# A change to a kernel

A Trainium2 kernel in raw Bass for eight cores. Each change is traced through the code before it is run; then its result is given, and at the end why.

## The inputs

From the reference program:

~~~python
kernel_name = 'mk_hybrid_d1_jaxref_1024_caf3f5'
~~~

The reference program's inputs, by name, type and shape, before any split over the cores:

~~~text
L0_attn_a_x: float32 [8, 4096, 1024]
L0_attn_a_proj_q: float32 [8, 1024, 128]
L0_attn_a_proj_k: float32 [1024, 128]
L0_attn_a_proj_v: float32 [1024, 128]
L0_attn_a_proj_o: float32 [8, 1024, 128]
L0_attn_b_Wk: float32 [1024, 1024]
L0_attn_b_bk: float32 [1024]
L0_attn_b_Wv: float32 [1024, 1024]
L0_attn_b_bv: float32 [1024]
L0_attn_b_ln_g: float32 [1024]
L0_attn_b_ln_b: float32 [1024]
L0_attn_b_Wo: float32 [1024, 1024]
L0_attn_b_bo: float32 [1024]
L0_ffn_w_gate: int32 [3072, 1024]
L0_ffn_w_up: int32 [3072, 1024]
L0_ffn_w_down: int32 [1024, 3072]
~~~

## The kernel

This version passes the check below. Parts that the changes do not touch are left out, as marked.

~~~python
import numpy as np
from contextlib import ExitStack
import concourse.bass as bass
import concourse.mybir as mybir
from concourse.bass_utils import run_bass_kernel_spmd
F32 = mybir.dt.float32
BF16 = mybir.dt.bfloat16
I32 = mybir.dt.int32
AF = mybir.ActivationFunctionType
ALU = mybir.AluOpType
AX = mybir.AxisListType
S, D, HID, NH, DK = 4096, 1024, 3072, 8, 128
NT = S // 128
NQ = 8
EPS = 1e-5
S127 = float(np.float32(1.0 / 127.0))
QUAT_BOUND = [
    (0, [(1, 0, 0), (-1, 1, 1), (-1, 2, 2), (-1, 3, 3)]),
    (1, [(1, 0, 1), (1, 1, 0), (1, 2, 3), (-1, 3, 2)]),
    (2, [(1, 0, 2), (-1, 1, 3), (1, 2, 0), (1, 3, 1)]),
    (3, [(1, 0, 3), (1, 1, 2), (-1, 2, 1), (1, 3, 0)]),
]
QUAT_RETR = [
# ... lines 24 to 27 left out
]
QORDER = [(0, 0, 0), (0, 1, 0), (1, 0, 0), (1, 1, 0), (0, 1, 1), (1, 1, 1), (0, 2, 0), (1, 2, 0),
          (0, 2, 1), (1, 2, 1), (0, 3, 0), (1, 3, 0), (0, 3, 1), (1, 3, 1)]
SLOTS = 19
QHEADS = {6: (0,), 8: (1,), 10: (2,), 12: (3,), 14: (4, 5), 16: (6, 7)}
NB0 = 10
HM = 7
class Slots:
    def __init__(self, sems):
        self.sems, self.n, self.at = sems, [0] * len(sems), {}
    def count(self, key, i):
        self.n[i] += 16
        self.at[key] = (self.sems[i], self.n[i])
        return self.sems[i]
    def wait(self, E, key):
        E.wait_ge(*self.at[key])
def build():
    nc = bass.Bass("TRN2", target_bir_lowering=False, dynamic_dma_scratch_size=16384)
    dx0 = nc.dram_tensor("x0", [S, D], F32, kind="ExternalInput")
    dpq = nc.dram_tensor("pq", [128, NH * 1024], F32, kind="ExternalInput")
    dpk = nc.dram_tensor("pk", [128, 1024], F32, kind="ExternalInput")
    dpv = nc.dram_tensor("pv", [128, 1024], F32, kind="ExternalInput")
    dpo = nc.dram_tensor("po", [128, NH * 1024], F32, kind="ExternalInput")
    dWk = nc.dram_tensor("Wk", [128, 8 * D], F32, kind="ExternalInput")
    dbk = nc.dram_tensor("bk", [1, D], F32, kind="ExternalInput")
    dWv = nc.dram_tensor("Wv", [128, 8 * D], F32, kind="ExternalInput")
    dbv = nc.dram_tensor("bv", [1, D], F32, kind="ExternalInput")
    dlng = nc.dram_tensor("lng", [128, 8], F32, kind="ExternalInput")
    dlnb = nc.dram_tensor("lnb", [128, 8], F32, kind="ExternalInput")
    dWo = nc.dram_tensor("Wo", [128, 8 * D], F32, kind="ExternalInput")
    dbo = nc.dram_tensor("bo", [1, D], F32, kind="ExternalInput")
    dwgu = nc.dram_tensor("wgu", [128, 48 * 1024], I32, kind="ExternalInput")
    dwd = nc.dram_tensor("wd", [128, 24 * 1024], I32, kind="ExternalInput")
    dy = nc.dram_tensor("y", [S, D], F32, kind="ExternalOutput")
    dx1 = nc.dram_tensor("x1s", [S, D], F32)
    dx2 = nc.dram_tensor("x2s", [S, D], F32)
    dx3 = nc.dram_tensor("x3s", [S, D], F32)
    dwgu16 = nc.dram_tensor("wgu16", [128, 48 * 1024], BF16)
    dwd16 = nc.dram_tensor("wd16", [128, 24 * 1024], BF16)
    with ExitStack() as g:
        T = lambda *a: g.enter_context(nc.sbuf_tensor(*a))
        sem = lambda name: g.enter_context(nc.semaphore(name))
# ... lines 70 to 74 left out
        cast = Slots([sem("w_cast0"), sem("w_cast1")])
        NCAST = 18
        def stage_a():
            with ExitStack() as aw:
                TA = lambda *a: aw.enter_context(nc.sbuf_tensor(*a))
# ... lines 80 to 85 left out
                poT = TA("poT", [128, NH * 1024], BF16)
                Q_all = [TA(f"Q_all{i}", [128, NH * 512], BF16) for i in range(2)]
                O_st = [TA(f"O_st{i}", [128, NH * 512], BF16) for i in range(2)]
                NPT = 8
                PT = [TA(f"PT{i}", [128, 1024], BF16) for i in range(NPT)]
                NXB = 6
                xb = [TA(f"xa{i}", [128, D], F32) for i in range(NXB)]
                xn = [TA(f"xna{i}", [128, D], BF16) for i in range(3)]
                bns = [TA(f"bnsa{i}", [128, 12], F32) for i in range(2)]
                mv = TA("mva", [128, 2 * NT], F32)
                rstd = TA("rstda", [128, NT], F32)
                nmr = TA("nmra", [128, NT], F32)
                sq = TA("sq", [128, 512], BF16)
                tot = TA("tot", [32, 512], F32)
                rec = TA("rec", [32, 512], F32)
                ones2d = TA("ones2d", [128, 128], BF16)
# ... lines 102 to 108 left out
                PA = lambda n, w: aw.enter_context(nc.psum_tensor(n, [128, w], F32))
# ... lines 110 to 113 left out
                const_ok = sem("a_const")
                pos_ok = sem("a_pos")
                pkv_ok = sem("a_pkv")
                pq_ok = sem("a_pq")
                po_ok = sem("a_po")
                xl = Slots([sem(f"a_xl{i}") for i in range(NXB)])
                xs = Slots([sem(f"a_xs{i}") for i in range(NXB)])
# ... lines 121 to 146 left out
                qk_ok = sem("a_qk")
                exp_ok = sem("a_exp")
                pv_ok = sem("a_pv")
                s_ok = sem("a_s")
                add_ok = sem("a_add")
                rec_ok = sem("a_rec")
                o_ok = sem("a_o")
                y_ok = sem("a_y")
                res_ok = sem("a_res")
                CONSTS = 7
                def xt_out(t):
                    return bass.AP(xT, t * 128, [[8 * S, 128], [S, 8], [1, 128]])
                def sync(E):
                    def xload(t):
                        if t >= NXB:
                            E.wait_ge(ap_ok, t - NXB + 1)
                        E.dma_start(xb[t % NXB][:, :], dx0[t * 128:(t + 1) * 128, :]).then_inc(
                            xl.count(("n", t), t % NXB), 16)
                    for t in range(NXB - 1):
# ... lines 166 to 168 left out
                    for b in range(NQ):
                        for tt in range(4):
                            t = 4 * b + tt
                            if t < NXB:
                                E.wait_ge(ap_ok, NT)
                            else:
                                xs.wait(E, t - NXB)
                            E.dma_start(xb[t % NXB][:, :], dx0[t * 128:(t + 1) * 128, :]).then_inc(
                                xl.count(("r", t), t % NXB), 16)
                        for tt in range(4):
                            t = 4 * b + tt
                            E.wait_ge(res_ok, 2 * t + 2)
                            E.dma_start(dx1[t * 128:(t + 1) * 128, :], xb[t % NXB][:, :]).then_inc(
                                xs.count(t, t % NXB), 16)
                    for t in range(NT - NXB, NT):
                        xs.wait(E, t)
                def gpsimd(E):
                    E.memset(ceps[:, :], EPS).then_inc(const_ok, 1)
                    E.dma_start(pk_sb[:, :], dpk[:, :]).then_inc(pkv_ok, 16)
                    E.dma_start(pv_sb[:, :], dpv[:, :]).then_inc(pkv_ok, 16)
                    E.memset(ones2d[:, :], 1.0).then_inc(const_ok, 1)
                    E.dma_start(pq_sb[:, :], dpq[:, :]).then_inc(pq_ok, 16)
                    E.memset(ones_col[:, :], 1.0).then_inc(const_ok, 1)
                    E.memset(triu[:, :], 0.0).then_inc(const_ok, 1)
                    E.memset(ident[:, :], 1.0).then_inc(const_ok, 1)
                    E.wait_ge(const_ok, 5)
                    E.affine_select(out=ident[:, :], in_=ident[:, :], compare_op=ALU.is_equal, fill=0.0,
                                    base=0, pattern=[[-1, 128]], channel_multiplier=1).then_inc(const_ok, 1)
                    E.affine_select(out=triu[:, :], in_=triu[:, :], compare_op=ALU.is_gt, fill=1.0,
                                    base=0, pattern=[[-1, 128]], channel_multiplier=1).then_inc(const_ok, 1)
                    E.iota(posi[:, :], pattern=[[128, NT]], base=1, channel_multiplier=1).then_inc(pos_ok, 1)
                    def ksquare(b, heads):
                        E.wait_ge(k_ok, b + 1)
                        if b:
                            E.wait_ge(kn_ps, b)
                        if heads:
                            E.wait_ge(qn_ps, heads)
                        E.tensor_tensor(sq[:, :], K_fm[:, b * 512:(b + 1) * 512],
                                        K_fm[:, b * 512:(b + 1) * 512], ALU.mult).then_inc(ksq_ok, 1)
                    def qsquare(n, blocks=NQ):
                        b, h = n // NH, n % NH
                        E.wait_ge(q_ok, n + 1)
                        if n:
                            E.wait_ge(qn_ps, n)
                        E.wait_ge(kn_ps, blocks)
                        src = Q_all[b % 2][:, h * 512:(h + 1) * 512]
                        E.tensor_tensor(sq[:, :], src, src, ALU.mult).then_inc(qsq_ok, 1)
                    heads = 0
                    for u in range(3, SLOTS, 2):
                        for h in QHEADS.get(u - 1, ()):
                            qsquare(h, (u - 3) // 2)
                            heads += 1
                        ksquare((u - 3) // 2, heads)
                    E.dma_start(poT[:, :], dpo[:, :]).then_inc(po_ok, 16)
                    n = 0
                    for src, dst, k in ((dwgu, dwgu16, 12), (dwd, dwd16, 6)):
                        for i in range(k):
                            qsquare(NH + 2 * n)
                            qsquare(NH + 2 * n + 1)
                            if n >= 2:
                                cast.wait(E, n - 2)
                            E.dma_start(dst[:, i * 4096:(i + 1) * 4096],
                                        src[:, i * 4096:(i + 1) * 4096]).then_inc(cast.count(n, n % 2), 16)
                            n += 1
                    for n in range(NH + 2 * NCAST, NQ * NH):
                        qsquare(n)
                def vector(E):
                    def stats(t):
                        xl.wait(E, ("n", t))
                        b = bns[t % 2]
                        if t >= 2:
                            E.wait_ge(mv_ok, t - 1)
                        E.bn_stats(b[:, 0:6], xb[t % NXB][:, 0:512])
                        E.bn_stats(b[:, 6:12], xb[t % NXB][:, 512:1024]).then_inc(bn_ok, 1)
                        E.wait_ge(bn_ok, t + 1)
                        E.bn_aggr(mv[:, 2 * t:2 * t + 2], b[:, :]).then_inc(mv_ok, 1)
                    def negmean(u):
                        E.wait_ge(rstd_ok, u + 1)
                        E.scalar_tensor_tensor(nmr[:, 2 * u:2 * u + 2], mv[:, 4 * u:4 * u + 4:2], -1.0,
                                               rstd[:, 2 * u:2 * u + 2], ALU.mult, ALU.mult).then_inc(nmr_ok, 1)
                    def knorm(b):
                        E.wait_ge(kn_ps, b + 1)
                        E.tensor_reduce(kmax[:, b:b + 1], psF[:, :], AX.X, ALU.max).then_inc(kn_ok, 1)
                    def qout(n, ps):
                        b, h = n // NH, n % NH
                        E.wait_ge(qps_ok, n + 1)
                        if b >= 2:
                            E.wait_ge(qk_ok, 128 * (b - 1))
                        E.tensor_copy(Q_all[b % 2][:, h * 512:(h + 1) * 512], ps[:, :]).then_inc(q_ok, 1)
                    def qnorm(n, ps):
                        E.wait_ge(qn_ps, n + 1)
                        E.wait_ge(mxq_ok, n // NH)
                        E.tensor_reduce(qmax[:, n % NH:n % NH + 1], ps[:, :], AX.X, ALU.max).then_inc(qn_ok, 1)
                    def bound(b):
                        E.wait_ge(qn_ok, NH * (b + 1))
                        E.tensor_reduce(mxq[:, :], qmax[:, :], AX.X, ALU.max).then_inc(mxq_ok, 1)
                        E.wait_ge(mxq_ok, b + 1)
                        E.wait_ge(kn_ok, NQ + 1)
                        E.wait_ge(crt_ok, b)
                        E.tensor_tensor(bnd[:, :], mxq[:, :], mxk[:, :], ALU.mult).then_inc(csq_ok, 1)
                        E.wait_ge(crt_ok, b + 1)
                        if b >= 2:
                            E.wait_ge(exp_ok, 128 * (b - 1))
                        E.tensor_scalar(negc[b % 2][:, :], bnd[:, :], -1.0, None, ALU.mult).then_inc(negc_ok, 1)
                    def sums(n):
                        E.wait_ge(s_ok, 4 * n + 4)
                        E.wait_ge(add_ok, 4 * n)
                        E.tensor_copy(tot[:, :], psS[0:32, :]).then_inc(add_ok, 1)
                        for i in range(1, 4):
                            E.wait_ge(add_ok, 4 * n + i)
                            E.tensor_tensor(tot[:, :], psS[32 * i:32 * i + 32, :], tot[:, :],
                                            ALU.add).then_inc(add_ok, 1)
                        E.wait_ge(add_ok, 4 * n + 4)
                        E.wait_ge(o_ok, 4 * n)
                        E.reciprocal(rec[:, :], tot[:, :]).then_inc(rec_ok, 1)
                    def scale(n, i):
                        b, h = n // NH, n % NH
                        E.wait_ge(pv_ok, n + 1)
                        E.wait_ge(rec_ok, n + 1)
                        if b >= 2:
                            E.wait_ge(y_ok, NH * (b - 1))
                        E.tensor_tensor(O_st[b % 2][32 * i:32 * i + 32, h * 512:(h + 1) * 512],
                                        psO[n % 2][32 * i:32 * i + 32, :], rec[:, :],
                                        ALU.mult).then_inc(o_ok, 1)
                    def yout(n, ps):
                        t, ds = n // 2, n % 2
                        if ds == 0:
                            xl.wait(E, ("r", t))
                        E.wait_ge(y_ok, n + 1)
                        xh = xb[t % NXB][:, ds * 512:ds * 512 + 512]
                        E.tensor_tensor(xh, ps, xh, ALU.add).then_inc(res_ok, 1)
                    E.wait_ge(pos_ok, 1)
                    E.tensor_copy(rpos[:, :], posi[:, :]).then_inc(pos_ok, 1)
                    for u in range(SLOTS):
# ... lines 303 to 312 left out
                        if u >= 4 and u % 2 == 0:
                            knorm((u - 4) // 2)
                    E.wait_ge(kn_ok, NQ)
                    E.tensor_reduce(mxk[:, :], kmax[:, :], AX.X, ALU.max).then_inc(kn_ok, 1)
                    bound(0)
                    for n in range(NQ * NH):
                        b, h = n // NH, n % NH
                        if n >= NH + 1:
                            yout(n - NH - 1, psF[:, :])
# ... lines 322 to 324 left out
                            scale(n - 1, 1)
                        if b + 1 < NQ:
                            qout(n + NH, psF)
                            qnorm(n + NH, psF)
                        if n:
                            scale(n - 1, 2)
                            scale(n - 1, 3)
                        if h == NH - 1 and b + 1 < NQ:
                            bound(b + 1)
                    yout(NQ * NH - NH - 1, psF[:, :])
                    n = NQ * NH - 1
                    sums(n)
                    for i in range(4):
# ... lines 338 to 340 left out
                def scalar(E):
# ... lines 342 to 346 left out
                    def kout(b):
                        E.wait_ge(kps_ok, b + 1)
                        E.activation(K_fm[:, b * 512:(b + 1) * 512], psL[0][:, 0:512], AF.Identity,
                                     bias=0.0, scale=1.0).then_inc(k_ok, 1)
                    def vout(b):
                        E.wait_ge(vps_ok, b + 1)
                        E.activation(Vt[:, b * 512:(b + 1) * 512], psL[0][:, 512:1024], AF.Identity,
                                     bias=0.0, scale=1.0).then_inc(v_ok, 1)
                    def qout(h):
                        E.wait_ge(qps_ok, h + 1)
                        E.activation(Q_all[0][:, h * 512:(h + 1) * 512], psO[h % 2][:, :], AF.Identity,
                                     bias=0.0, scale=1.0).then_inc(q_ok, 1)
                    def apply(t):
                        E.wait_ge(nmr_ok, t // 2 + 1)
                        if t >= 3:
                            E.wait_ge(tr_ok, t - 2)
                        E.activation(xn[t % 3][:, :], xb[t % NXB][:, :], AF.Identity, bias=nmr[:, t:t + 1],
                                     scale=rstd[:, t:t + 1]).then_inc(ap_ok, 1)
                    def istd(u):
                        E.wait_ge(mv_ok, 2 * u + 2)
# ... lines 367 to 386 left out
                    def root(b):
                        E.wait_ge(csq_ok, b + 1)
                        E.activation(bnd[:, :], bnd[:, :], AF.Ln, bias=0.0, scale=1.0).then_inc(cln_ok, 1)
                        E.wait_ge(cln_ok, b + 1)
                        E.activation(bnd[:, :], bnd[:, :], AF.Exp, bias=0.0, scale=0.5).then_inc(crt_ok, 1)
                    root(0)
                    for b in range(NQ):
                        E.wait_ge(negc_ok, b + 1)
                        for e in range(128 * b, 128 * b + 128):
                            if e % 128 == 126 and b + 1 < NQ:
                                root(b + 1)
                            E.wait_ge(qk_ok, e + 1)
                            if e >= NPT:
                                E.wait_ge(s_ok, (e - NPT) // 4 + 1)
                            E.activation(PT[e % NPT][:, :], psL[e % 2][:, :], AF.Exp, bias=negc[b % 2][:, :],
                                         scale=1.0).then_inc(exp_ok, 1)
                def tensor(E):
                    def qproj(n, ps, cs):
                        b, h = n // NH, n % NH
                        for c in cs:
                            i = E.matmul(ps[:, :], pq_sb[:, (h * 8 + c) * 128:(h * 8 + c) * 128 + 128],
                                         xT[:, c * S + b * 512:c * S + b * 512 + 512],
                                         start=(c == 0), stop=(c == 7))
                        if cs[-1] == 7:
                            i.then_inc(qps_ok, 1)
                    def qnorm(n, ps):
                        E.wait_ge(qsq_ok, n + 1)
                        E.matmul(ps[:, :], ones2d[:, :], sq[:, :], start=True, stop=True).then_inc(qn_ps, 1)
                    def knorm(b):
                        E.wait_ge(ksq_ok, b + 1)
                        E.wait_ge(kn_ok, b)
                        E.matmul(psF[:, :], ones2d[:, :], sq[:, :], start=True, stop=True).then_inc(kn_ps, 1)
                    def turn(t):
                        E.wait_ge(ap_ok, t + 1)
                        if t >= 2:
                            E.wait_ge(xTd_ok if t % 2 else xTa_ok, t // 2)
                        for c in range(8):
                            i = E.transpose(psT[t % 2][:, c * 128:(c + 1) * 128], xn[t % 3][:, c * 128:(c + 1) * 128],
                                            ident[:, :])
                        i.then_inc(tr_ok, 1)
# ... lines 427 to 436 left out
                    def vproj(b, tts):
                        if b:
                            E.wait_ge(v_ok, b)
                        for tt in tts:
                            t = 4 * b + tt
                            for c in range(8):
                                i = E.matmul(psL[0][:, 512 + tt * 128:512 + tt * 128 + 128],
                                             xT[:, c * S + t * 128:c * S + t * 128 + 128],
                                             pv_sb[:, c * 128:(c + 1) * 128],
                                             start=(tt == 0 and c == 0), stop=(tt == 3 and c == 7),
                                             skip_group_check=True)
                        if tts[-1] == 3:
                            i.then_inc(vps_ok, 1)
                    E.wait_ge(const_ok, CONSTS)
                    for u in range(1, SLOTS):
# ... lines 452 to 469 left out
                        if odd:
                            vproj(b, (0, 1))
                        for h in QHEADS.get(u, ()):
                            if h == 0:
                                E.wait_ge(pq_ok, 16)
                            if h >= 2:
                                E.wait_ge(q_ok, h - 1)
                            qproj(h, psO[h % 2], range(8))
                    E.wait_ge(k_ok, NQ)
                    E.wait_ge(v_ok, NQ)
                    def qk(e):
                        b, h, j = e // 128, e // 16 % 8, e % 16
                        if j == 0:
                            E.wait_ge(q_ok, NH * b + h + 1)
                        if e >= 2:
                            E.wait_ge(exp_ok, e - 1)
                        for half in range(2):
                            mt = 2 * j + half
                            i = E.matmul(psL[e % 2][:, half * 512:half * 512 + 512],
                                         K_fm[:, mt * 128:(mt + 1) * 128], Q_all[b % 2][:, h * 512:(h + 1) * 512],
                                         start=True, stop=True)
                        i.then_inc(qk_ok, 1)
                    def pv(e):
                        n, j = e // 16, e % 16
                        E.wait_ge(exp_ok, e + 1)
                        if j == 0:
                            if n == 0:
# ... lines 497 to 503 left out
                                         start=(mt == 0), stop=(mt == NT - 1), skip_group_check=True)
                        if j == 15:
                            i.then_inc(pv_ok, 1)
                    def quad(d):
                        n, k = d // 4, d % 4
                        if k == 0:
                            if n == 0:
                                E.wait_ge(qn_ok, NH)
                            else:
                                E.wait_ge(add_ok, 4 * n)
                        for r in range(8):
                            e, g = 4 * d + r // 2, r % 4
                            i = E.matmul(psS[32 * g:32 * g + 32, :], ones2d[:, 0:32],
                                         PT[e % NPT][:, r % 2 * 512:r % 2 * 512 + 512],
                                         start=(k == 0 and r < 4), stop=(k == 3 and r >= 4),
                                         skip_group_check=True)
                        i.then_inc(s_ok, 1)
                    def yproj(n, ps, hs):
                        b, nsub, ds = n // 8, n % 8 // 2, n % 2
                        for h in hs:
                            i = E.matmul(ps, O_st[b % 2][:, h * 512 + nsub * 128:h * 512 + nsub * 128 + 128],
                                         poT[:, h * 1024 + ds * 512:h * 1024 + ds * 512 + 512],
                                         start=(h == 0), stop=(h == NH - 1))
                        if hs[-1] == NH - 1:
                            i.then_inc(y_ok, 1)
                    QSTEP = {1: (0, 1), 2: (2, 3), 3: (4,), 4: (5,), 5: (6,), 6: (7,)}
                    YSTEP = {11: (0,), 12: (1, 2), 13: (3, 4), 14: (5, 6), 15: (7,)}
                    E.wait_ge(kn_ok, NQ)
                    qk(0)
                    qk(1)
                    for e in range(1024):
# ... lines 535 to 541 left out
                            elif j == 1 and n:
                                E.wait_ge(qn_ok, n + NH)
                            qproj(n + NH, psF, QSTEP[j])
                        if j == 9 and n + NH < NQ * NH:
                            E.wait_ge(q_ok, n + NH + 1)
                            qnorm(n + NH, psF)
                        if j in YSTEP and n >= NH:
                            if j == 11:
                                if n == NH:
                                    E.wait_ge(po_ok, 16)
                                E.wait_ge(o_ok, 4 * NH * (n // NH))
                                if n + NH < NQ * NH:
                                    E.wait_ge(qn_ok, n + NH + 1)
                                else:
                                    E.wait_ge(res_ok, n - NH)
                            yproj(n - NH, psF[:, :], YSTEP[j])
                        if e % 4 == 0 and e:
                            quad(e // 4 - 1)
                    quad(255)
                    E.wait_ge(exp_ok, 1024)
                    E.wait_ge(o_ok, 4 * NQ * NH)
                    for g in range(8):
                        n = NQ * NH - NH + g
# ... lines 565 to 573 left out
        def stage_bcd():
            with ExitStack() as bw:
                TB = lambda *a: bw.enter_context(nc.sbuf_tensor(*a))
                NP, NWR, NX, NXN = 16, 6, 5, 4
# ... lines 578 to 608 left out
                PB = lambda n, w: bw.enter_context(nc.psum_tensor(n, [128, w], F32))
# ... lines 610 to 651 left out
                def fronts(p):
                    return 6 <= p <= 13
                def mids(p):
                    return 7 <= p <= 14
                def norm_block(p):
                    return 0 if p == 5 else p - 6 if 7 <= p <= 13 else None
# ... lines 658 to 673 left out
                def xbuf(s, t):
                    return xb[xb_at[s, t] % NX]
                def tcols(dst, t):
                    return bass.AP(dst, t % 4 * 128, [[4096, 128], [512, 8], [1, 128]])
                def plane(buf, comp):
                    return bass.AP(buf, comp * 256, [[4096, 128], [1024, 4], [1, 256]])
                def flat(buf):
                    return bass.AP(buf, 0, [[1024, 128], [256, 4], [1, 256]])
                def rows(t):
                    return slice(t % NT * 128, t % NT * 128 + 128)
                def sync(E):
                    def xload(s, t):
                        n = xb_at[s, t]
                        if n >= NX:
                            s0, t0 = xb_key[n - NX]
                            if s0 == "e":
                                xs.wait(E, t0)
                                E.wait_ge(ap_ok, xn_at["2", t0] + 1)
                            else:
                                E.wait_ge(ap_ok, xn_at[s0, t0] + 1)
                        if s == "1":
                            rs.wait(E, (t // 4, 0, t % 4))
                            rs.wait(E, (t // 4, 1, t % 4))
                        src = dx1 if s == "B" else dx2
                        E.dma_start(xbuf(s, t)[:, :], src[rows(t), :]).then_inc(xl.count((s, t), n % NX), 16)
                    def turn(s, t, dst):
                        n = xn_at[s, t]
                        E.wait_ge(ap_ok, n + 1)
                        E.dma_start_transpose(out=tcols(dst, t), in_=xn[n % NXN][:, :]).then_inc(
                            tl.count((s, t), n % NXN), 16)
                    def rload(p, ds, i):
                        t = 4 * p + i
                        if p or ds:
                            rs.wait(E, (p - (ds == 0), 1 - ds, i))
                        if p >= 8 and ds == 0:
                            xs.wait(E, t - NT)
                        E.dma_start(xr[i][:, :], (dx1 if p < 8 else dx3)[rows(t), ds * 512:ds * 512 + 512]).then_inc(
                            rl.count((p, ds, i), i), 16)
                    def rstore(p, ds, i):
                        E.wait_ge(res_ok, 8 * p + 4 * ds + i + 1)
                        E.dma_start((dx2 if p < 8 else dy)[rows(4 * p + i), ds * 512:ds * 512 + 512],
                                    xr[i][:, :]).then_inc(rs.count((p, ds, i), i), 16)
                    for t in range(4):
                        xload("B", t)
# ... lines 718 to 762 left out
                    for i in range(4):
                        rs.wait(E, (NP - 1, 1, i))
                def gpsimd(E):
                    E.memset(onesq[:, :], 1.0).then_inc(one_ok, 1)
                    E.memset(row0[:, :], 0.0).then_inc(one_ok, 1)
                    E.wait_ge(one_ok, 2)
                    E.memset(row0[0:1, :], 1.0).then_inc(one_ok, 1)
                    E.memset(carry_bf[:, :], 0.0).then_inc(one_ok, 1)
                    cast.wait(E, NCAST - 2)
                    cast.wait(E, NCAST - 1)
                    for m in range(36 * NP):
                        if m >= NWR:
                            p, i = (m - NWR) // 36, (m - NWR) % 36
                            if i < 24:
                                E.wait_ge(gu_ok, 24 * p + i + 1)
                            elif i % 6 == 5:
                                E.wait_ge(y_ok, 8 * p + 4 * ((i - 24) // 6) + 4)
                            else:
                                E.wait_ge(dn_ok, 10 * p + (i - 24) // 6 * 5 + i % 6 + 1)
                        i = m % 36
                        src = dwgu16[:, i * 2048:(i + 1) * 2048] if i < 24 else \
                            dwd16[:, (i - 24) * 2048:(i - 23) * 2048]
                        E.dma_start(wr[m % NWR][:, :], src).then_inc(wl.count(m, m % NWR), 16)
                        if m == 36:
                            for dst, src in ((bcol, dlnb), (gcol, dlng)):
                                E.dma_start(dst[:, :], src[:, :]).then_inc(cwo_ok, 16)
                            for dst, src in ((bkp, dbk), (bvp, dbv), (carry, dbo)):
                                E.dma_start(dst[:, :], bass.AP(src, 0, [[0, 128], [1, 1024]])).then_inc(cwo_ok, 16)
                        if m % 5 == 0 and 40 <= m < 160:
                            j = (m - 40) // 5
                            dst, src = ((Wgo, dWo), (Wk, dWk), (Wv, dWv))[j // 8]
                            c = slice(j % 8 * 1024, j % 8 * 1024 + 1024)
                            E.dma_start(dst[:, c], src[:, c]).then_inc(cwo_ok if j < 8 else cwk_ok, 16)
                def vector(E):
                    nb = 0
                    def stats(s, t, src):
                        nonlocal nb
                        b = bns[nb % 2]
                        nb += 1
                        E.bn_stats(b[:, 0:6], src[:, 0:512])
                        E.bn_stats(b[:, 6:12], src[:, 512:1024]).then_inc(bn_ok, 1)
                        E.wait_ge(bn_ok, nb)
                        E.bn_aggr(mv[s][:, 2 * t:2 * t + 2], b[:, :]).then_inc(mv_ok[s], 1)
                    def xstats(s, t):
                        xl.wait(E, (s, t))
                        stats(s, t, xbuf(s, t))
                    def negmean(s, t, n, count):
                        E.wait_ge(mv_ok[s], t + n)
                        E.wait_ge(rstd_ok[s], count)
                        E.scalar_tensor_tensor(nmr[s][:, t:t + n], mv[s][:, 2 * t:2 * t + 2 * n:2], -1.0,
                                               rstd[s][:, t:t + n], ALU.mult, ALU.mult).then_inc(nmr_ok[s], 1)
                    def residual(p, ds, i):
                        rl.wait(E, (p, ds, i))
                        E.wait_ge(y_ok, 8 * p + 4 * ds + i + 1)
                        E.scalar_tensor_tensor(xr[i][:, :], psY[i][:, :], S127, xr[i][:, :],
                                               ALU.mult, ALU.add).then_inc(res_ok, 1)
                    def quat(table, i, n, a, out):
                        two, r = i // 14, i % 14
# ... lines 821 to 826 left out
                        if QORDER[r][2]:
                            E.tensor_tensor(plane(out, oc) if j == 3 else flat(s1), flat(s1), flat(s2),
                                            ALU.add if terms[j][0] > 0 else ALU.subtract).then_inc(qs, 1)
                        else:
                            E.tensor_tensor(flat(s2 if j else s1), plane(a, terms[j][1]),
                                            plane(keys, terms[j][2]), ALU.mult).then_inc(qs, 1)
                    def bound(b, i):
                        if i == 0:
                            E.wait_ge(kn_ok, 4 * b + 4)
                        if i == 12 and b:
                            E.wait_ge(ap_ok, xn_at["r", 4 * b - 1] + 1)
                        quat(QUAT_BOUND, i, 2 * b, vals, bb)
                    def retrieve(b, i):
                        if i == 0:
                            E.wait_ge(mem_ok, 4 * b + 4)
                        if i == 12:
                            E.wait_ge(cs_ps, b + 1)
                        quat(QUAT_RETR, i, 2 * b + 1, vals, bb)
# ... lines 845 to 865 left out
                    def unit(b):
                        E.wait_ge(nrl, 2 * b + 2)
                        for c in range(4):
                            E.tensor_tensor(plane(keys, c), plane(keys, c), flat(rn), ALU.mult).then_inc(kn_ok, 1)
# ... lines 870 to 892 left out
                    def ones_plus(b):
                        E.tensor_scalar(r1p[:, 4 * b:4 * b + 4], rstd["1"][:, 4 * b:4 * b + 4],
                                        1.0, None, ALU.add).then_inc(r1p_ok, 1)
# ... lines 896 to 965 left out
                    def root(s, t, n):
                        nonlocal nl
                        E.wait_ge(mv_ok[s], t + n)
                        r = rstd[s][:, t:t + n]
                        E.activation(r, mv[s][:, 2 * t + 1:2 * t + 2 * n:2], AF.Ln, bias=ceps[:, :],
                                     scale=1.0).then_inc(lnx_ok, 1)
                        nl += 1
                        E.wait_ge(lnx_ok, nl)
                        E.activation(r, r, AF.Exp, bias=0.0, scale=-0.5).then_inc(rstd_ok[s], 1)
# ... lines 975 to 981 left out
                    def normal(s, t, count):
                        root(s, t, 4)
                        E.wait_ge(rstd_ok[s], count)
                        for i in range(4):
                            apply(s, t + i, xbuf(s, t + i)[:, :], count)
# ... lines 987 to 1187 left out
def kernel(**inputs):
    nc = build()
    in_maps = _shard_inputs(inputs)
    res = run_bass_kernel_spmd(nc, in_maps, core_ids=list(range(8)))
    return np.stack([r["y"] for r in res.results], axis=0)
~~~

## The check

Each version is built for the chip and then run in the instruction-level simulator with its race detector on. The run must end, and the outputs must be finite and agree with the reference within bounds. A version can fail by a data race, a semaphore race, a deadlock, NaN or inf, wrong values, a read of memory that it has not written, or a refusal by the build. The simulator fills memory that was never written with NaN and refuses most reads of bytes that still belong to an earlier tile.

## Change 1, to the kernel above

~~~diff
--- before.py
+++ after.py
@@ -28,8 +28,14 @@
 ]
 QORDER = [(0, 0, 0), (0, 1, 0), (1, 0, 0), (1, 1, 0), (0, 1, 1), (1, 1, 1), (0, 2, 0), (1, 2, 0),
           (0, 2, 1), (1, 2, 1), (0, 3, 0), (1, 3, 0), (0, 3, 1), (1, 3, 1)]
+POOL_T = [(j, 0) for j in range(11)]
+DVE_T = []
+BATCH = ([(j, 1) for j in range(8)], [(j, 1) for j in range(8, 11)] + [(j, i) for j in range(11, 16) for i in range(2)])
+SQ_AT = 8
+NPA = len(POOL_T) - 1
+NDA = len(DVE_T) + 4
 SLOTS = 19
-QHEADS = {6: (0,), 8: (1,), 10: (2,), 12: (3,), 14: (4, 5), 16: (6, 7)}
+QHEADS = {u: (u - 7,) for u in range(7, 15)}
 NB0 = 10
 HM = 7
 class Slots:
@@ -86,15 +92,17 @@
                 poT = TA("poT", [128, NH * 1024], BF16)
                 Q_all = [TA(f"Q_all{i}", [128, NH * 512], BF16) for i in range(2)]
                 O_st = [TA(f"O_st{i}", [128, NH * 512], BF16) for i in range(2)]
-                NPT = 8
-                PT = [TA(f"PT{i}", [128, 1024], BF16) for i in range(NPT)]
-                NXB = 6
+                NPT, NXB = 11, 6
                 xb = [TA(f"xa{i}", [128, D], F32) for i in range(NXB)]
                 xn = [TA(f"xna{i}", [128, D], BF16) for i in range(3)]
                 bns = [TA(f"bnsa{i}", [128, 12], F32) for i in range(2)]
                 mv = TA("mva", [128, 2 * NT], F32)
                 rstd = TA("rstda", [128, NT], F32)
                 nmr = TA("nmra", [128, NT], F32)
+                PT = [TA(f"PT{i}", [128, 1024], BF16) for i in range(NPT - 3)] + [pk_sb, pv_sb, xn[2]]
+                accp = [xb[4][:, 0:512], xb[4][:, 512:1024]]
+                accd = xb[5][:, 0:512]
+                part = [xn[0][:, 0:512], xn[0][:, 512:1024], xn[1][:, 0:512]]
                 sq = TA("sq", [128, 512], BF16)
                 tot = TA("tot", [32, 512], F32)
                 rec = TA("rec", [32, 512], F32)
@@ -114,7 +122,7 @@
                 const_ok = sem("a_const")
                 pos_ok = sem("a_pos")
                 pkv_ok = sem("a_pkv")
-                pq_ok = sem("a_pq")
+                pql = Slots([sem(f"a_pq{i}") for i in range(2)])
                 po_ok = sem("a_po")
                 xl = Slots([sem(f"a_xl{i}") for i in range(NXB)])
                 xs = Slots([sem(f"a_xs{i}") for i in range(NXB)])
@@ -147,6 +155,8 @@
                 qk_ok = sem("a_qk")
                 exp_ok = sem("a_exp")
                 pv_ok = sem("a_pv")
+                pl_ok = sem("a_pl")
+                da_ok = sem("a_da")
                 s_ok = sem("a_s")
                 add_ok = sem("a_add")
                 rec_ok = sem("a_rec")
@@ -169,25 +179,24 @@
                     for b in range(NQ):
                         for tt in range(4):
                             t = 4 * b + tt
-                            if t < NXB:
+                            if t < 4:
                                 E.wait_ge(ap_ok, NT)
                             else:
-                                xs.wait(E, t - NXB)
-                            E.dma_start(xb[t % NXB][:, :], dx0[t * 128:(t + 1) * 128, :]).then_inc(
-                                xl.count(("r", t), t % NXB), 16)
+                                xs.wait(E, t - 4)
+                            E.dma_start(xb[tt][:, :], dx0[t * 128:(t + 1) * 128, :]).then_inc(
+                                xl.count(("r", t), tt), 16)
                         for tt in range(4):
                             t = 4 * b + tt
                             E.wait_ge(res_ok, 2 * t + 2)
-                            E.dma_start(dx1[t * 128:(t + 1) * 128, :], xb[t % NXB][:, :]).then_inc(
-                                xs.count(t, t % NXB), 16)
-                    for t in range(NT - NXB, NT):
+                            E.dma_start(dx1[t * 128:(t + 1) * 128, :], xb[tt][:, :]).then_inc(
+                                xs.count(t, tt), 16)
+                    for t in range(NT - 4, NT):
                         xs.wait(E, t)
                 def gpsimd(E):
                     E.memset(ceps[:, :], EPS).then_inc(const_ok, 1)
                     E.dma_start(pk_sb[:, :], dpk[:, :]).then_inc(pkv_ok, 16)
                     E.dma_start(pv_sb[:, :], dpv[:, :]).then_inc(pkv_ok, 16)
                     E.memset(ones2d[:, :], 1.0).then_inc(const_ok, 1)
-                    E.dma_start(pq_sb[:, :], dpq[:, :]).then_inc(pq_ok, 16)
                     E.memset(ones_col[:, :], 1.0).then_inc(const_ok, 1)
                     E.memset(triu[:, :], 0.0).then_inc(const_ok, 1)
                     E.memset(ident[:, :], 1.0).then_inc(const_ok, 1)
@@ -214,24 +223,44 @@
                         src = Q_all[b % 2][:, h * 512:(h + 1) * 512]
                         E.tensor_tensor(sq[:, :], src, src, ALU.mult).then_inc(qsq_ok, 1)
                     heads = 0
-                    for u in range(3, SLOTS, 2):
+                    for u in range(3, SLOTS):
                         for h in QHEADS.get(u - 1, ()):
-                            qsquare(h, (u - 3) // 2)
+                            qsquare(h, (u - 2) // 2)
                             heads += 1
-                        ksquare((u - 3) // 2, heads)
+                        if u % 2:
+                            ksquare((u - 3) // 2, heads)
+                        if u < 11:
+                            E.wait_ge(ap_ok, 2 * u - 2)
+                            if u >= 5:
+                                pql.wait(E, u - 5)
+                            h = slice((u - 3) * 1024, (u - 2) * 1024)
+                            E.dma_start(pq_sb[:, h], dpq[:, h]).then_inc(pql.count(u - 3, u % 2), 16)
                     E.dma_start(poT[:, :], dpo[:, :]).then_inc(po_ok, 16)
-                    n = 0
-                    for src, dst, k in ((dwgu, dwgu16, 12), (dwd, dwd16, 6)):
-                        for i in range(k):
-                            qsquare(NH + 2 * n)
-                            qsquare(NH + 2 * n + 1)
-                            if n >= 2:
-                                cast.wait(E, n - 2)
-                            E.dma_start(dst[:, i * 4096:(i + 1) * 4096],
-                                        src[:, i * 4096:(i + 1) * 4096]).then_inc(cast.count(n, n % 2), 16)
-                            n += 1
-                    for n in range(NH + 2 * NCAST, NQ * NH):
-                        qsquare(n)
+                    def castw(n):
+                        src, dst, i = (dwgu, dwgu16, n) if n < 12 else (dwd, dwd16, n - 12)
+                        if n >= 2:
+                            cast.wait(E, n - 2)
+                        E.dma_start(dst[:, i * 4096:(i + 1) * 4096],
+                                    src[:, i * 4096:(i + 1) * 4096]).then_inc(cast.count(n, n % 2), 16)
+                    def tile(n, i):
+                        j, half = POOL_T[i]
+                        return PT[(16 * n + j) % NPT][:, half * 512:half * 512 + 512]
+                    def padd(n, i):
+                        E.wait_ge(exp_ok, 16 * n + POOL_T[i][0] + 1)
+                        acc = accp[n % 2]
+                        if NPA * n + i > 1:
+                            E.wait_ge(pl_ok, NPA * n + i - 1)
+                        if i == 1 and n >= 2:
+                            E.wait_ge(da_ok, NDA * (n - 1))
+                        E.tensor_tensor(acc, tile(n, 0) if i == 1 else acc, tile(n, i), ALU.add).then_inc(pl_ok, 1)
+                    E.wait_ge(ap_ok, NT)
+                    for n in range(NQ * NH):
+                        for i in range(1, len(POOL_T)):
+                            padd(n, i)
+                            if POOL_T[i][0] == SQ_AT and n + NH < NQ * NH:
+                                qsquare(n + NH)
+                        if n % 2 and n // 2 < NCAST:
+                            castw(n // 2)
                 def vector(E):
                     def stats(t):
                         xl.wait(E, ("n", t))
@@ -259,20 +288,56 @@
                         E.wait_ge(qn_ps, n + 1)
                         E.wait_ge(mxq_ok, n // NH)
                         E.tensor_reduce(qmax[:, n % NH:n % NH + 1], ps[:, :], AX.X, ALU.max).then_inc(qn_ok, 1)
-                    def bound(b):
+                    def bound_sq(b):
                         E.wait_ge(qn_ok, NH * (b + 1))
                         E.tensor_reduce(mxq[:, :], qmax[:, :], AX.X, ALU.max).then_inc(mxq_ok, 1)
                         E.wait_ge(mxq_ok, b + 1)
                         E.wait_ge(kn_ok, NQ + 1)
                         E.wait_ge(crt_ok, b)
                         E.tensor_tensor(bnd[:, :], mxq[:, :], mxk[:, :], ALU.mult).then_inc(csq_ok, 1)
+                    def bound(b):
                         E.wait_ge(crt_ok, b + 1)
                         if b >= 2:
                             E.wait_ge(exp_ok, 128 * (b - 1))
                         E.tensor_scalar(negc[b % 2][:, :], bnd[:, :], -1.0, None, ALU.mult).then_inc(negc_ok, 1)
+                    def dadd(n, i):
+                        k = NDA * n + i
+                        if i < len(DVE_T):
+                            j, half = DVE_T[i]
+                            E.wait_ge(exp_ok, 16 * n + j + 1)
+                            new = PT[(16 * n + j) % NPT][:, half * 512:half * 512 + 512]
+                        else:
+                            E.wait_ge(pl_ok, NPA * (n + 1))
+                            new = accp[n % 2]
+                        if i == 1:
+                            j, half = DVE_T[0]
+                            old = PT[(16 * n + j) % NPT][:, half * 512:half * 512 + 512]
+                            if n:
+                                E.wait_ge(da_ok, k - 1)
+                        else:
+                            old = accd
+                            E.wait_ge(da_ok, k - 1)
+                        E.tensor_tensor(accd, old, new, ALU.add).then_inc(da_ok, 1)
+                    def split(n):
+                        acc = accd if DVE_T else accp[n % 2]
+                        k = NDA * n + len(DVE_T)
+                        if DVE_T:
+                            E.wait_ge(da_ok, k)
+                        else:
+                            E.wait_ge(pl_ok, NPA * (n + 1))
+                        if n:
+                            E.wait_ge(s_ok, 2 * n)
+                        E.tensor_copy(part[0], acc).then_inc(da_ok, 1)
+                        E.wait_ge(da_ok, k + 1)
+                        E.tensor_tensor(acc, acc, part[0], ALU.subtract).then_inc(da_ok, 1)
+                        E.wait_ge(da_ok, k + 2)
+                        E.tensor_copy(part[1], acc).then_inc(da_ok, 1)
+                        E.wait_ge(da_ok, k + 3)
+                        E.tensor_tensor(part[2], acc, part[1], ALU.subtract).then_inc(da_ok, 1)
                     def sums(n):
-                        E.wait_ge(s_ok, 4 * n + 4)
-                        E.wait_ge(add_ok, 4 * n)
+                        E.wait_ge(s_ok, 2 * n + 2)
+                        if n:
+                            E.wait_ge(rec_ok, n)
                         E.tensor_copy(tot[:, :], psS[0:32, :]).then_inc(add_ok, 1)
                         for i in range(1, 4):
                             E.wait_ge(add_ok, 4 * n + i)
@@ -295,7 +360,7 @@
                         if ds == 0:
                             xl.wait(E, ("r", t))
                         E.wait_ge(y_ok, n + 1)
-                        xh = xb[t % NXB][:, ds * 512:ds * 512 + 512]
+                        xh = xb[t % 4][:, ds * 512:ds * 512 + 512]
                         E.tensor_tensor(xh, ps, xh, ALU.add).then_inc(res_ok, 1)
                     E.wait_ge(pos_ok, 1)
                     E.tensor_copy(rpos[:, :], posi[:, :]).then_inc(pos_ok, 1)
@@ -314,7 +379,9 @@
                             knorm((u - 4) // 2)
                     E.wait_ge(kn_ok, NQ)
                     E.tensor_reduce(mxk[:, :], kmax[:, :], AX.X, ALU.max).then_inc(kn_ok, 1)
+                    bound_sq(0)
                     bound(0)
+                    E.wait_ge(ap_ok, NT)
                     for n in range(NQ * NH):
                         b, h = n // NH, n % NH
                         if n >= NH + 1:
@@ -325,12 +392,20 @@
                             scale(n - 1, 1)
                         if b + 1 < NQ:
                             qout(n + NH, psF)
-                            qnorm(n + NH, psF)
                         if n:
                             scale(n - 1, 2)
                             scale(n - 1, 3)
+                        for i in range(1, len(DVE_T) - 1):
+                            dadd(n, i)
+                        if b + 1 < NQ:
+                            qnorm(n + NH, psF)
+                        if h == NH - 1 and b + 1 < NQ:
+                            bound_sq(b + 1)
+                        for i in range(max(1, len(DVE_T) - 1), len(DVE_T) + 1 if DVE_T else 0):
+                            dadd(n, i)
                         if h == NH - 1 and b + 1 < NQ:
                             bound(b + 1)
+                        split(n)
                     yout(NQ * NH - NH - 1, psF[:, :])
                     n = NQ * NH - 1
                     sums(n)
@@ -393,11 +468,18 @@
                     for b in range(NQ):
                         E.wait_ge(negc_ok, b + 1)
                         for e in range(128 * b, 128 * b + 128):
-                            if e % 128 == 126 and b + 1 < NQ:
+                            if e % 128 == 125 and b + 1 < NQ:
                                 root(b + 1)
                             E.wait_ge(qk_ok, e + 1)
                             if e >= NPT:
-                                E.wait_ge(s_ok, (e - NPT) // 4 + 1)
+                                n, j = (e - NPT) // 16, (e - NPT) % 16
+                                for half in range(2):
+                                    if (j, half) in POOL_T:
+                                        E.wait_ge(pl_ok, NPA * n + max(1, POOL_T.index((j, half))))
+                                    elif (j, half) in DVE_T:
+                                        E.wait_ge(da_ok, NDA * n + max(1, DVE_T.index((j, half))))
+                                    else:
+                                        E.wait_ge(s_ok, 2 * n + 1 + ((j, half) in BATCH[1]))
                             E.activation(PT[e % NPT][:, :], psL[e % 2][:, :], AF.Exp, bias=negc[b % 2][:, :],
                                          scale=1.0).then_inc(exp_ok, 1)
                 def tensor(E):
@@ -470,8 +552,7 @@
                         if odd:
                             vproj(b, (0, 1))
                         for h in QHEADS.get(u, ()):
-                            if h == 0:
-                                E.wait_ge(pq_ok, 16)
+                            pql.wait(E, h)
                             if h >= 2:
                                 E.wait_ge(q_ok, h - 1)
                             qproj(h, psO[h % 2], range(8))
@@ -504,18 +585,19 @@
                                          start=(mt == 0), stop=(mt == NT - 1), skip_group_check=True)
                         if j == 15:
                             i.then_inc(pv_ok, 1)
-                    def quad(d):
-                        n, k = d // 4, d % 4
+                    def batch(n, k):
                         if k == 0:
                             if n == 0:
                                 E.wait_ge(qn_ok, NH)
                             else:
                                 E.wait_ge(add_ok, 4 * n)
-                        for r in range(8):
-                            e, g = 4 * d + r // 2, r % 4
-                            i = E.matmul(psS[32 * g:32 * g + 32, :], ones2d[:, 0:32],
-                                         PT[e % NPT][:, r % 2 * 512:r % 2 * 512 + 512],
-                                         start=(k == 0 and r < 4), stop=(k == 3 and r >= 4),
+                        src = [PT[(16 * n + j) % NPT][:, half * 512:half * 512 + 512] for j, half in BATCH[k]]
+                        if k == 1:
+                            E.wait_ge(da_ok, NDA * (n + 1))
+                            src = src + part
+                        for r in range(len(src)):
+                            i = E.matmul(psS[32 * (r % 4):32 * (r % 4) + 32, :], ones2d[:, 0:32], src[r],
+                                         start=(k == 0 and r < 4), stop=(k == 1 and r >= len(src) - 4),
                                          skip_group_check=True)
                         i.then_inc(s_ok, 1)
                     def yproj(n, ps, hs):
@@ -526,8 +608,8 @@
                                          start=(h == 0), stop=(h == NH - 1))
                         if hs[-1] == NH - 1:
                             i.then_inc(y_ok, 1)
-                    QSTEP = {1: (0, 1), 2: (2, 3), 3: (4,), 4: (5,), 5: (6,), 6: (7,)}
-                    YSTEP = {11: (0,), 12: (1, 2), 13: (3, 4), 14: (5, 6), 15: (7,)}
+                    QSTEP = {1: (0,), 2: (1, 2), 3: (3,), 4: (4,), 5: (5,), 6: (6,), 7: (7,)}
+                    YSTEP = {12: (0, 1), 13: (2, 3), 14: (4, 5), 15: (6, 7)}
                     E.wait_ge(kn_ok, NQ)
                     qk(0)
                     qk(1)
@@ -542,11 +624,11 @@
                             elif j == 1 and n:
                                 E.wait_ge(qn_ok, n + NH)
                             qproj(n + NH, psF, QSTEP[j])
-                        if j == 9 and n + NH < NQ * NH:
+                        if j == 10 and n + NH < NQ * NH:
                             E.wait_ge(q_ok, n + NH + 1)
                             qnorm(n + NH, psF)
                         if j in YSTEP and n >= NH:
-                            if j == 11:
+                            if j == 12:
                                 if n == NH:
                                     E.wait_ge(po_ok, 16)
                                 E.wait_ge(o_ok, 4 * NH * (n // NH))
@@ -555,9 +637,11 @@
                                 else:
                                     E.wait_ge(res_ok, n - NH)
                             yproj(n - NH, psF[:, :], YSTEP[j])
-                        if e % 4 == 0 and e:
-                            quad(e // 4 - 1)
-                    quad(255)
+                        if j == 0 and n:
+                            batch(n - 1, 1)
+                        if j == 8:
+                            batch(n, 0)
+                    batch(NQ * NH - 1, 1)
                     E.wait_ge(exp_ok, 1024)
                     E.wait_ge(o_ok, 4 * NQ * NH)
                     for g in range(8):
~~~

### Trace

1. Hunks in order.
 - New tables: `POOL_T` is (0..10, half 0), `DVE_T` is empty, `NPA` = 10, `NDA` = 4. `BATCH[0]` has 8 tiles and `BATCH[1]` has 3 + 10 = 13. `QHEADS` is one head per slot, 7..14.
 - Tiles: the PT ring grows from 8 to 11 over `pk_sb`, `pv_sb`, `xn[2]`; `accp` lies in `xb[4]`, `part` in `xn[0]`/`xn[1]`.
 - Semaphores: `pq_ok` becomes two `pql`; `pl_ok` and `da_ok` are new.
 - sync: residual tiles use `xb[0..3]`.
 - gpsimd: the pq load in slices, `padd`, `castw` after odd heads.
 - vector: `bound_sq`/`bound`, `dadd` (never called), `split`, new `sums` waits.
 - scalar: `root` at 125, new ring waits.
 - tensor: `pql` waits, `batch` for `quad`, moved QSTEP, YSTEP, qnorm.

2. Coverage of the sum. Each head has 32 half tiles: 11 on Pool, 8 + 13 on the PE, so 32, none twice. `batch(n,1)` has 13 + 3 parts = 16 matmuls. `start=(k == 0 and r < 4)` opens each quadrant once; stop falls on r = 12..15, once per quadrant. Outputs are `psS[32*(r%4)...]`, so the quadrants stay separate. The three bf16 parts preserve the fp32 sum to about fp32 precision, so the denominator holds.

3. Does `padd` count correctly? Head 0: i=1 adds tiles 0 and 1 with no pl wait; i=2 waits pl 1; i=10 waits pl 9 and leaves 10. Head 1, i=1 waits pl 10. Head 2, i=1 waits `da_ok` 4, which is `split(0)` finished, and reuses `accp[0]`. Head 63 ends at 640. The Trainium skill's GPSIMD page says consecutive Pool instructions are no barrier between cores; the explicit pl wait is there anyway.

4. `split(n)`: it waits `pl_ok` 10(n+1) and, for n>0, `s_ok` 2n. Tensor order is batch(0,0), batch(0,1), batch(1,0), and so on, so 2n means `batch(n-1,1)` has read `part`. The four steps wait k+1, k+2, k+3 between themselves. The skill's VectorE page warns that a same-engine read after write needs a semaphore; these waits supply it. The operands are SBUF, start at partition 0, and are legal for VectorE and Pool. Mixed bf16/fp32 inputs stand on the engines' conversion of streams to fp32.

5. Reuse of the PT ring. exp(11) overwrites tile 0: it waits `pl_ok` 1 (the first add reads tiles 0 and 1) and `s_ok` 1. exp(12), tile 1: pl max(1,1) = 1. exp(21), tile 10 of head 0: pl 10 and `s_ok` 2, because (10,1) is in `BATCH[1]`. exp(22), tile 11: `s_ok` 2. Does anything guard the pv matmul that reads the same tile? Every tile has at least one half in a batch; batch(n,0) is issued at j=8 and batch(n,1) at the next head's j=0. If the left-out call order keeps pv(e) ahead, the PE's in-order completion covers it; that call lies in lines 535 to 541.

6. Aliases at first use. exp(8) writes `pk_sb` after `qk_ok` 9; kproj and vproj matmuls were issued earlier on the PE, whose MATMULs complete in program order by the skill's TensorE page. exp(10) writes `xn[2]`, last read by transpose 29, under the same cover. `split(0)` writes `xn[0]` after pl 10, hence after exp and qk. `padd` writes `xb[4]` after `E.wait_ge(ap_ok, NT)`, so apply(28) has read it, and bn_stats precedes apply. Residual loads touch only slots 0..3. All first reads of the aliases follow the new writes.

7. Could slots and residual loads clash? For t<4 the load waits `ap_ok` 32, then t=4 waits store 0. Stores wait `res_ok` 2t+2, and `yout` uses `xb[t % 4]`, matching `xb[tt]`. The last waits cover stores 28..31. Loads of block b+1 follow stores of block b, which need only block b's projections: no cycle.

8. pq slices. Pool u=3..10 issues keys 0..7 on slot u%2; from u=5 it waits for key u-5, the previous on that slot. Tensor slot 7 waits key 0, slot 14 waits key 7. Slice h covers columns 1024h on, as `(h * 8 + c) * 128` reads. Later blocks read all slices after the eight waits. The pacing wait at u=10, `ap_ok` 18, needs transposes only up to 15, well before slot 14's demand.

9. Sharing of `sq` in the prologue. At u=8 qsquare(0) waits kn_ps (8-2)//2 = 3, the squares made at 3, 5, 7. At u=9 qsquare(1) waits 3, then ksquare(3) waits qn_ps 2. At u=10 the wait is 4. At u=15 qsquare(7) waits 6, then ksquare(6) waits 8 heads. The counts match. The tensor, vector and scalar halves of the prologue are partly left out (lines 303 to 312, 367 to 386, 452 to 469); whether they consume `QHEADS` on odd slots is not shown.

10. Deadlock in the main loop, middle head n. Tensor j=0 `batch(n-1,1)` waits da 4n, so `split(n-1)`, which needs exp 16(n-1)+11 and the vector's qnorm, whose PE matmul is at j=10 of head n-1. Meanwhile exp(16n) needs tile 5 of head n-1: pl and `s_ok` 2n-1, already issued at j=8. exp(16n+3) is the first to need `s_ok` 2n; the batch precedes it. Tensor j=8 waits add 4n from `sums(n-1)`, which follows `split(n-1)`. qproj ends at j=7; Pool squares after tile 8's add; qnorm at j=10: consistent.

11. Block end, e%128 = 125 (j=13). `root` waits for `bound_sq`, which needs qnorm at j=10 and the Pool square after exp j=8; both precede j=13. `bound` then waits crt and comes before `split(n)`, whose needs (pl to j=10) are already satisfied. exp(128(b+1)) waits negc. No cycle. YSTEP starts at 12, and its `j == 12` test moved with it; `qn_ok` n+9 then comes from the vector's qnorm.

12. `sums`: tot's overwrite waits `rec_ok` n, so the reciprocal of n-1 has read it. psS is rewritten by batch(n+1,0) only after add 4(n+1). At the tail, batch(63,1) waits da 256, sums(63) waits s 128 = 2·64. Casts 0..17 fall on odd heads 1..35, with `cast.wait(n-2)`.

13. Space and names. The aliases replace rather than add storage; three semaphores are added. `pk_sb` and `pv_sb` are declared in left-out lines; the DMAs give them 1024 columns.

14. Weighing: no printed line yields a fault. The riskiest new access is exp's overwrite of a PT tile read by Pool, PE batch and pv; it is closed by the paired `pl_ok` and `s_ok` waits. The residual doubt is the unseen prologue with odd-slot heads. The forecast is a pass.

Verdict before the run: it passes the check (chance of passing: 77 in 100).

### Result

The version passed the check. It also gave the right result on a Trainium2 chip.

## Why change 1 passed

A near version failed with a semaphore race:

~~~text
SemaphoreRace: PE (I-10349) waits for semaphore $106 a_pq1 >= 16, which can be met by Pool (I-254) (incremented it to 16) and also by Pool (I-261) (incremented it to 32): on hardware the wait may pass after either.
~~~

From that version to this one:

~~~diff
--- before.py
+++ after.py
@@ -232,4 +232,6 @@
                         if u < 11:
                             E.wait_ge(ap_ok, 2 * u - 2)
+                            if u >= 5:
+                                pql.wait(E, u - 5)
                             h = slice((u - 3) * 1024, (u - 2) * 1024)
                             E.dma_start(pq_sb[:, h], dpq[:, h]).then_inc(pql.count(u - 3, u % 2), 16)
~~~

The place where it could most easily have broken is the sliced load of `pq_sb`. Eight DMAs share the two semaphores of `pql`: key h = u-3 counts on slot u%2, so keys 0, 2, 4, 6 use `a_pq1` and keys 1, 3, 5, 7 use `a_pq0`, four of 16 on each. The tensor queue waits 16 for key 0.

From u = 5 Pool runs `pql.wait(E, u - 5)`, which is the key issued two trips earlier on the same semaphore: key 0 at 16 before key 2 is issued. So one load at most is in flight per semaphore, and 16 can come from key 0 alone.

The near version lacks those two lines. Its message names `a_pq1 >= 16`, met by Pool I-254 (to 16) and by I-261 (to 32): keys 0 and 2, the first and second to count on that semaphore. `E.wait_ge(ap_ok, 2 * u - 2)` paces Pool by the scalar engine's work; it does not wait for an earlier load to land.

The rule is in the message and on the skill's DMA page: two DMAs in flight on one semaphore can fill each other's count, because up to 16 engines finish independently. Without the wait, the projection could read a slice not fully landed; on a chip, not run.

The trace in hindsight. Step 8 reached the deciding line: "from u=5 it waits for key u-5, the previous on that slot". It did not say that this wait keeps the semaphore race away, and step 14 ranked the PT overwrite as riskiest instead. Steps 5, 6 and 9 leaned on left-out lines: the order of `pv(e)`, the kproj reads, and the prologue on odd slots. The pass settles, for the simulator, the doubt over odd-slot heads, the deadlock question of steps 10 and 11, and the operand legality of step 4; the chip's right result agrees.

To carry over. When one bulk DMA is split into slices that share a few semaphores and are waited for one by one, check that the next one on a semaphore is issued only after the previous slice there has landed, or after the wait that counts the previous slice has passed; pacing on another engine's progress that follows neither does not make the wait safe.
